# A change to a kernel

A Trainium2 kernel in raw Bass. Each change is traced through the code before it is run; then its result is given, and at the end why.

## The inputs

From the reference program:

~~~python
kernel_name = 'mk_adj_preln_d2_adj_r2_d24bcc'
_drawn_inputs = setup_inputs
def setup_inputs(seed: int=0):
    np.random.seed(seed)
    _w = jnp.asarray
    def _rec_inputs():
        import jax
        import jax.numpy as jnp
        _gk = jax.random.key(seed)
        x = -0.000929 + 1 * jax.random.normal(jax.random.fold_in(_gk, 1), (8192, 64), jnp.float32)
        _a = jax.random.bernoulli(jax.random.fold_in(_gk, 2), 0.000976562, (8192, 8192))
        _a = jnp.logical_or(_a, jnp.eye(8192, dtype=bool))
        _af = _a.astype(jnp.float32)
        _af = _af * jax.random.uniform(jax.random.fold_in(_gk, 3), (8192, 8192), jnp.float32, 0.05, 1)
        adj = _af
        return (x, adj)
    x, adj = _rec_inputs()
    def _L0_gnn_setup():
        import jax, jax.numpy as jnp
        import numpy as np
        P_DROP = 0.1
        key = jax.random.key(seed)
        k1, k2, k3 = jax.random.split(key, 3)
        N, D = (8192, 64)
        x = jax.random.normal(k1, (N, D), dtype=jnp.float32)
        adj = jax.random.uniform(k2, (N, N), dtype=jnp.float32)
        u = jax.random.uniform(k3, (N, D), dtype=jnp.float32)
        return {'x': x, 'adj': adj, 'u': u}
    _L0_gnn_all = _L0_gnn_setup()
    _L0_gnn_in = {k: v for k, v in _L0_gnn_all.items() if k in ('u',)}
    del _L0_gnn_all
    def _L1_gnn_setup():
        import jax, jax.numpy as jnp
        import numpy as np
        HOP = 2
        N = 8192
        HIDDEN = 64
        key = jax.random.key(seed)
        k1, k2, k3 = jax.random.split(key, 3)
        user_embs = jax.random.normal(k1, (N, HIDDEN), dtype=jnp.float32)
        adj = jax.random.uniform(k2, (N, N), dtype=jnp.float32)
        limit = float(np.sqrt(6.0 / (2 * HIDDEN + HIDDEN)))
        W = jax.random.uniform(k3, (HOP, 2 * HIDDEN, HIDDEN), dtype=jnp.float32, minval=-limit, maxval=limit)
        return {'user_embs': user_embs, 'adj': adj, 'W': W}
    _L1_gnn_all = _L1_gnn_setup()
    _L1_gnn_in = {k: v for k, v in _L1_gnn_all.items() if k in ('W',)}
    del _L1_gnn_all
    return {'x': x, 'adj': adj, 'L0_gnn_u': _L0_gnn_in['u'], 'L1_gnn_W': _L1_gnn_in['W']}
def setup_inputs(seed=0):
    import zlib
    import numpy as np
    out = dict(_drawn_inputs(seed))
    spreads = {}
    factors = {}
    for name, (base, spread) in spreads.items():
        noise = np.random.default_rng([zlib.crc32(name.encode()), seed]).standard_normal(out[name].shape)
        drawn = base * np.exp(spread * noise) if base else spread * noise
        out[name] = jnp.asarray(drawn.astype(out[name].dtype))
    for name, factor in factors.items():
        out[name] = (out[name] * factor).astype(out[name].dtype)
    return out
~~~

## The kernel

This version passes the check below. Lines that stand in the diff are not repeated here, as marked.

~~~python
from contextlib import ExitStack
import numpy as np
import concourse.bass as bass
from concourse import mybir
N, D = 8192, 64
P = 128
BLK = 512
NB = N // BLK
Q = BLK // P
# ... lines 10 to 15 stand in the diff
PT = KT // PRE
F32 = mybir.dt.float32
BF16 = mybir.dt.bfloat16
# ... lines 19 to 25 stand in the diff
        def bank(name, shape):
            return ctx.enter_context(nc.psum_tensor(name, shape, F32))
        def sem(name):
            return ctx.enter_context(nc.semaphore(name))
        ring = sb("ring", [P, SLOTS, Q * BLK])
        diag = sb("diag", [P, 2, Q * BLK])
        H = sb("H", [P, KT, 2 * D])
        X = sb("X", [P, KT, D])
# ... lines 34 to 46 stand in the diff
        wb = sb("wb", [D, 2, D])
        zeros = sb("zeros", [P, BLK], BF16)
        epsb = sb("epsb", [P, 1])
# ... lines 50 to 55 stand in the diff
        psZ = bank("psZ", [P, Q * D])
        slot_full = [sem(f"slot_full{k}") for k in range(SLOTS)]
        slot_free = [sem(f"slot_free{k}") for k in range(SLOTS)]
        diag_full, consts = sem("diag_full"), sem("consts")
        x_in = [sem(f"x_in{k}") for k in range(PRE)]
        u_in = [sem(f"u_in{k}") for k in range(PRE)]
# ... lines 62 to 79 stand in the diff
                sp.dma_start(X[:, k * PT:(k + 1) * PT, :],
                             x[:, k * PT * D:(k + 1) * PT * D]).then_inc(x_in[k], 16)
                if k >= 1:
                    sp.wait_ge(u_used, k)
                sp.dma_start(U_[:, :], u[:, k * PT * D:(k + 1) * PT * D]).then_inc(u_in[k], 16)
                if k == 0:
                    for s in range(SLOTS):
                        sp.dma_start(slot(s), adj[s]).then_inc(slot_full[s], 16)
            for s in range(SLOTS, NB):
                sp.wait_ge(slot_free[s % SLOTS], s // SLOTS)
                sp.dma_start(slot(s), adj[s]).then_inc(slot_full[s % SLOTS], 16)
            with sp.Fori(1, NB) as i:
# ... lines 92 to 115 stand in the diff
                nc.tensor.matmul(ps[:, :], zeros[:, 0:P], zeros[:, :], start=True, stop=False, skip_group_check=True)
            def one(ps, moving, h, start=False):
                for q in range(Q):
                    lo = D * (q % 2)
                    m = nc.tensor.matmul(ps[lo:lo + D, :], h(q), moving[:, q * BLK:(q + 1) * BLK],
                                         start=start and q < 2, stop=q >= Q - 2, skip_group_check=True)
                return m
            def two(ps, moving, h):
                for q in range(Q):
                    m = nc.tensor.matmul(ps[:, :], h(q), moving[:, q * BLK:(q + 1) * BLK],
                                         start=False, stop=q == Q - 1, skip_group_check=True)
                return m
            def left(j):
                return lambda q: H[:, Q * j + q, 0:D]
            def both(j):
                return lambda q: H[:, Q * j + q, :]
            def first_layer_rows():
                for q in range(Q):
                    c = slice(q * P, (q + 1) * P)
                    nc.tensor.matmul(psZ[:, q * D:(q + 1) * D], cat[:, c], eye2[:, :], start=True, stop=False)
                    m = nc.tensor.matmul(psZ[:, q * D:(q + 1) * D], fus[0:D, c], eye2[0:D, :], start=False, stop=True)
                m.then_inc(a_xp, 1)
            def transposes(src):
# ... lines 139 to 145 stand in the diff
                    m = nc.tensor.matmul(psZ[:, q * D:(q + 1) * D], hT[:, c], wb[:, hop, :], start=False, stop=True)
                return m
            pe.wait_ge(zero_ready, 1)
            pe.wait_ge(consts, 16 * 6)
            def row_a(i, first):
# ... lines 151 to 157 stand in the diff
                    if first:
                        if s % (NB // PRE) == 0:
                            pe.wait_ge(h0_ready, s // (NB // PRE) + 1)
                        pe.wait_ge(slot_full[s % SLOTS], 16 * (s // SLOTS + 1))
                        m = one(psU, slot(s), left(s))
                        m.then_inc(slot_free[s % SLOTS], 1)
                        continue
                    if s == 0:
                        first_layer_rows()
                    pe.wait_ge(slot_full[s % SLOTS], 16 * (USES * i + s // SLOTS + 1))
                    with pe.If(i < s + 1):
                        one(psU, slot(s), left(s)).then_inc(slot_free[s % SLOTS], 1)
                    with pe.Else():
                        pe.wait_ge(a_h1, s + 1)
                        two(psF, slot(s), both(s)).then_inc(slot_free[s % SLOTS], 1)
                nc.tensor.matmul(psU[:, 0:1], zeros[:, 0:P], zeros[:, 0:1], start=False, stop=True,
                                 skip_group_check=True).then_inc(a_done, 1)
            row_a(0, True)
            with pe.Fori(1, NB) as i:
                row_a(i, False)
# ... lines 178 to 240 stand in the diff
                                     ACT.Sqrt, bias=epsb[:, 0:1], scale=1.0 / D).then_inc(pre_std, 1)
# ... lines 242 to 270 stand in the diff
            def link(ins, base=0):
                count[0] += 1
                ins.then_inc(dchain, 1)
                dve.wait_ge(dchain, base + count[0])
            def norm(xin, xc, sq_, n, k0, base, var_sem, var_value, std_sem, h_out, last_sem):
                sum_, var, std, r, e, m = (st[:, j, k0:k0 + n] for j in range(6))
                wide = lambda a: a.unsqueeze(2).broadcast_to((P, n, D))
                link(nc.vector.tensor_reduce(sum_, xin, AX.X, ALU.add), base)
                link(nc.vector.tensor_scalar(m, sum_, 1.0 / D, None, ALU.mult), base)
                link(nc.vector.tensor_tensor(xc, xin, wide(m), ALU.subtract), base)
                link(nc.vector.tensor_tensor(sq_, xc, xc, ALU.mult), base)
                nc.vector.tensor_reduce(var, sq_, AX.X, ALU.add).then_inc(var_sem, 1)
                dve.wait_ge(std_sem, var_value)
                link(nc.vector.reciprocal(r, std), base)
                link(nc.vector.tensor_scalar(m, var, 1.0 / D, EPS, ALU.mult, ALU.add), base)
                link(nc.vector.tensor_tensor(e, r, r, ALU.mult), base)
                link(nc.vector.tensor_tensor(e, e, m, ALU.mult), base)
                link(nc.vector.tensor_scalar(e, e, -0.5, 1.5, ALU.mult, ALU.add), base)
                link(nc.vector.tensor_tensor(r, r, e, ALU.mult), base)
                return nc.vector.scalar_tensor_tensor(h_out, xc, 0.0, wide(r), ALU.max, ALU.mult)
            nc.vector.memset(zeros[:, :], 0.0).then_inc(zero_ready, 1)
            link(nc.vector.memset(epsb[:, :], EPS))
            link(nc.vector.memset(st[:, :, :], 0.0))
            for k in range(PRE):
                a, b = k * PT, (k + 1) * PT
                u3 = U_[:, :].rearrange("p (t d) -> p t d", d=D)
                s3 = sq[:, :].rearrange("p (t d) -> p t d", d=D)
                dve.wait_ge(x_in[k], 16)
                link(norm(X[:, a:b, :], H[:, a:b, 0:D], s3, PT, a, 0, pre_var, k + 1, pre_std, H[:, a:b, 0:D], None))
                dve.wait_ge(u_in[k], 16)
                link(nc.vector.tensor_scalar(s3, u3, float(np.float32(P_DROP)), float(np.float32(1.0) / np.float32(1.0 - P_DROP)),
                                             ALU.is_ge, ALU.mult))
                dve.sem_inc(u_used, 1)
                nc.vector.tensor_tensor(H[:, a:b, 0:D], H[:, a:b, 0:D], s3, ALU.mult).then_inc(h0_ready, 1)
            dve.wait_ge(h0_ready, PRE)
            base0 = count[0]
            per_row = 12
            with dve.Fori(0, NB) as i:
# ... lines 309 to 403 stand in the diff
    def tiles(a):
        return np.ascontiguousarray(np.asarray(a).reshape(KT, P, D).transpose(1, 0, 2)).reshape(P, KT * D)
    blocks = np.asarray(adj).reshape(NB, BLK, NB, Q, P).transpose(0, 2, 4, 3, 1)
    arrays = {
        "adj": np.ascontiguousarray(blocks).reshape(NB * NB, P, Q * BLK),
        "x": tiles(x),
        "u": tiles(L0_gnn_u),
        "w": np.ascontiguousarray(L1_gnn_W),
        "eye": np.eye(P, dtype=np.float32),
    }
# ... lines 414 to 420 stand in the diff
~~~

## The check

Each version is built for the chip and then run in the instruction-level simulator with its race detector on. The run must end, and the outputs must be finite and agree with the reference within bounds. A version can fail by a data race, a semaphore race, a deadlock, NaN or inf, wrong values, a read of memory that it has not written, or a refusal by the build. The simulator fills memory that was never written with NaN and refuses most reads of bytes that still belong to an earlier tile. The race detector takes semaphore waits and drains, with what follows from them, as order. Queue order serves between TensorE's matmuls and transposes, except in the row-tile case below; on another engine it does not order a compute instruction's write after an earlier compute instruction's read, whatever the distance. It also counts as data races, when nothing orders them, two engines on one PSUM bank and 32-partition quadrant, reads included; two matmuls from different row tiles of one tiling mode into one bank and quadrant; and two Pool instructions in which different Q7 cores both read or both write the same 16 partitions, the cores being counted from each operand's start partition. A wait on an engine's compute instruction covers its earlier compute instructions. Most reads of SBUF or PSUM bytes last written under another tensor's name are refused, padding included.

## Change 1, to the kernel above

~~~diff
--- before.py
+++ after.py
@@ -10,6 +10,8 @@
 KT = N // P
 SLOTS = 8
 USES = NB // SLOTS
+ITEMS = SLOTS // 2
+SETS = NB // ITEMS
 EPS = 1e-5
 P_DROP = 0.1
 PRE = 4
@@ -19,7 +21,12 @@
 ALU = mybir.AluOpType
 ACT = mybir.ActivationFunctionType
 AX = mybir.AxisListType
-def gnn_program(nc, adj, x, u, w, w_row, eye, out):
+def rows_in(a):
+    return ITEMS if a < SETS - 1 else ITEMS - 1
+def fours_before(a):
+    return sum(rows_in(c) * (c + 1) for c in range(a))
+ALL_FOURS = fours_before(SETS)
+def gnn_program(nc, adj, x, u, w, eye, out):
     with ExitStack() as ctx:
         def sb(name, shape, dt=F32):
             return ctx.enter_context(nc.sbuf_tensor(name, shape, dt))
@@ -34,13 +41,14 @@
         part = sb("part", [P, NB + 1, BLK])
         U_ = sb("U_", [P, PT * D])
         sq = sb("sq", [P, PT * D])
-        cat = sb("cat", [P, BLK])
-        fus = sb("fus", [P, BLK])
-        hT = sb("hT", [D, BLK])
+        cat2 = sb("cat2", [P, 2, BLK])
+        cat, fus = cat2[:, 0, :], cat2[:, 1, :]
+        hT = sb("hT", [D, 2, BLK])
         hs = sb("hs", [P, Q, D])
         h2s = sb("h2s", [P, Q, D])
         xs = sb("xs", [P, Q, D])
-        os_ = sb("os_", [P, Q, D])
+        xc = sb("xc", [P, Q, D])
+        col = sb("col", [P, Q, D])
         ident = sb("ident", [P, P])
         eye2 = sb("eye2", [P, D])
         wa = sb("wa", [P, 2, D])
@@ -50,6 +58,7 @@
         st = sb("st", [P, 8, KT])
         psU = bank("psU", [P, BLK])
         psF = bank("psF", [P, BLK])
+        psV = bank("psV", [P, BLK])
         psD1 = bank("psD1", [P, BLK])
         psD3 = bank("psD3", [P, BLK])
         psT = bank("psT", [D, BLK])
@@ -62,18 +71,38 @@
         u_used, h0_ready, pre_var, pre_std = sem("u_used"), sem("h0_ready"), sem("pre_var"), sem("pre_std")
         zero_ready = sem("zero_ready")
         dchain, settled = sem("dchain"), sem("settled")
-        a_done, a_u_out, a_f_out, a_part, a_xp = sem("a_done"), sem("a_u_out"), sem("a_f_out"), sem("a_part"), sem("a_xp")
+        a_done, a_u_out, a_f_out, a_part, a_xp = [sem(n) for n in ("a_done", "a_u_out", "a_f_out", "a_part", "a_xp")]
         a_var, a_std, a_x1, a_h1 = sem("a_var"), sem("a_std"), sem("a_x1"), sem("a_h1")
-        b_hs, b_d1, b_T, b_hT, b_cat0, b_done, b_cat, b_fout = [sem(n) for n in (
-            "b_hs", "b_d1", "b_T", "b_hT", "b_cat0", "b_done", "b_cat", "b_fout")]
+        b_hs, b_d1, b_T, b_hT, b_catlo, b_done, b_up, b_cat, b_fout = [sem(n) for n in (
+            "b_hs", "b_d1", "b_T", "b_hT", "b_catlo", "b_done", "b_up", "b_cat", "b_fout")]
         b_z, b_h2s, b_h2, b_d3, b_d3out = [sem(n) for n in ("b_z", "b_h2s", "b_h2", "b_d3", "b_d3out")]
-        c_hs, c_T, c_hT, c_done, c_cat, c_z, c_th, c_o, c_out, c_os = [sem(n) for n in (
-            "c_hs", "c_T", "c_hT", "c_done", "c_cat", "c_z", "c_th", "c_o", "c_out", "c_os")]
+        b_col, b_under, b_added = sem("b_col"), sem("b_under"), sem("b_added")
+        e_hs, e_T, e_hT, e_mm, e_cat, e_z, e_th, e_o, e_out = [sem(n) for n in (
+            "e_hs", "e_T", "e_hT", "e_mm", "e_cat", "e_z", "e_th", "e_o", "e_out")]
         block = ctx.enter_context(nc.Block())
         def settle(eng):
             eng.sem_inc(settled, 1)
         def slot(s):
             return ring[:, s % SLOTS, :]
+        def upper(eng, b, a, q, k, then, otherwise):
+            if q < a or k == 0:
+                return then()
+            with eng.If(b > k - 1):
+                then()
+            with eng.Else():
+                otherwise()
+        def under(eng, b, a, q, k, then, otherwise):
+            least = k + 2 - ITEMS * (a - q)
+            if least <= 0:
+                return then()
+            if least >= rows_in(a):
+                return otherwise()
+            with eng.If(b > least - 1):
+                then()
+            with eng.Else():
+                otherwise()
+        def fours(a, b):
+            return fours_before(a) + (a + 1) * b
         @block.sync
         def _(sp):
             for k in range(PRE):
@@ -92,24 +121,48 @@
                 for s in range(NB):
                     sp.wait_ge(slot_free[s % SLOTS], USES * i + s // SLOTS)
                     sp.dma_start(slot(s), adj[i * NB + s]).then_inc(slot_full[s % SLOTS], 16)
-            with sp.Fori(0, NB) as t:
-                for s in range(NB):
-                    with sp.If(t < s + 1):
-                        sp.wait_ge(slot_free[s % SLOTS], USES * (NB + t) + s // SLOTS)
-                        sp.sem_inc(slot_full[s % SLOTS], 16)
+            def load(k, use, block):
+                sp.wait_ge(slot_free[k], use)
+                settle(sp)
+                sp.dma_start(ring[:, k, :], block()).then_inc(slot_full[k], 16)
+            def skip(k, use):
+                sp.wait_ge(slot_free[k], use)
+                sp.sem_inc(slot_full[k], 16)
+            sp.dma_start(diag[:, 0, :], adj[NB * NB - 1]).then_inc(diag_full, 16)
+            for a in range(SETS):
+                with sp.Fori(0, rows_in(a)) as b:
+                    for q in range(a + 1):
+                        use = USES * NB + fours(a, b) + q
+                        for k in range(ITEMS):
+                            s = ITEMS * q + k
+                            upper(sp, b, a, q, k,
+                                  lambda: load(2 * k, use, lambda: adj[NB * NB - 1 - s - NB * (ITEMS * a + 1) - NB * b]),
+                                  lambda: skip(2 * k, use))
+                            under(sp, b, a, q, k,
+                                  lambda: load(2 * k + 1, use, lambda: adj[nc.s_assert_within(
+                                      NB * (NB - 1 - s) + NB - ITEMS * a - b, 0, NB * NB - 1,
+                                      skip_runtime_bounds_check_because="only rows with b > 0 get here where a is 0")]),
+                                  lambda: skip(2 * k + 1, use))
+                    sp.wait_ge(b_d3, ITEMS * a + 1 + b)
+                    settle(sp)
+                    where = NB * NB - 1 - (NB + 1) * (ITEMS * a + 1) - (NB + 1) * b
+                    with sp.If(b % 2 == 0):
+                        sp.dma_start(diag[:, 1, :], adj[where]).then_inc(diag_full, 16)
                     with sp.Else():
-                        sp.wait_ge(slot_free[s % SLOTS], USES * (NB + t) + s // SLOTS)
-                        settle(sp)
-                        sp.dma_start(slot(s), adj[NB * NB - 1 - s - t * NB]).then_inc(slot_full[s % SLOTS], 16)
-            with sp.Fori(0, NB) as t:
-                for s in range(NB):
-                    with sp.If(t < NB - 1 - s):
-                        sp.wait_ge(slot_free[s % SLOTS], USES * (2 * NB + t) + s // SLOTS)
-                        settle(sp)
-                        sp.dma_start(slot(s), adj[(NB - 1) * NB + s - t * NB]).then_inc(slot_full[s % SLOTS], 16)
-                    with sp.Else():
-                        sp.wait_ge(slot_free[s % SLOTS], USES * (2 * NB + t) + s // SLOTS)
-                        sp.sem_inc(slot_full[s % SLOTS], 16)
+                        sp.dma_start(diag[:, 0, :], adj[where]).then_inc(diag_full, 16)
+            def load_tail(r, j, use, row):
+                load((2 * r + j) % SLOTS, use, lambda: adj[NB * row + 1 - j])
+            base = USES * NB + ALL_FOURS
+            for j in range(2):
+                load_tail(0, j, base, NB - 1)
+            with sp.Fori(0, 3) as c:
+                for k in range(ITEMS):
+                    for j in range(2):
+                        load_tail(1 + k, j, base + (1 + k) // ITEMS + c, NB - 2 - k - ITEMS * c)
+            for j in range(2):
+                load_tail(13, j, base + 3, 2)
+            sp.wait_ge(slot_free[4], base + 3)
+            sp.dma_start(ring[:, 4, :], adj[NB]).then_inc(slot_full[4], 16)
         @block.tensor
         def _(pe):
             def open_bank(ps):
@@ -139,7 +192,7 @@
                 for q in range(Q):
                     m = nc.tensor.transpose(psT[:, q * P:(q + 1) * P], src[:, q, :], ident[:, :])
                 return m
-            def weights(hop):
+            def weights(hop, cat=cat, hT=hT[:, 0, :]):
                 for q in range(Q):
                     c = slice(q * P, (q + 1) * P)
                     nc.tensor.matmul(psZ[:, q * D:(q + 1) * D], cat[:, c], wa[:, hop, :], start=True, stop=False)
@@ -151,7 +204,6 @@
                 if not first:
                     pe.wait_ge(a_u_out, i)
                     pe.wait_ge(a_f_out, i)
-                    pe.wait_ge(a_part, i)
                 open_bank(psU)
                 open_bank(psF)
                 for s in range(NB):
@@ -178,63 +230,120 @@
             pe.wait_ge(a_u_out, NB)
             pe.wait_ge(a_f_out, NB)
             first_layer_rows()
-            pe.sem_inc(b_T, 1)
-            pe.wait_ge(diag_full, 32)
-            pe.wait_ge(a_part, NB)
-            with pe.Fori(0, NB) as t:
+            fixed = lambda h: lambda q: h[:, q, :]
+            def row_b(t, a=None, b=None):
                 pe.wait_ge(b_fout, t + 1)
                 open_bank(psF)
                 pe.wait_ge(b_hs, t + 1)
-                pe.wait_ge(diag_full, 16 * (t + 1))
-                pe.wait_ge(b_cat0, t + 1)
-                with pe.If(t % 2 == 0):
-                    one(psD1, diag[:, 0, :], lambda q: hs[:, q, :], start=True).then_inc(b_d1, 1)
-                with pe.Else():
-                    one(psD1, diag[:, 1, :], lambda q: hs[:, q, :], start=True).then_inc(b_d1, 1)
+                settle(pe)
                 transposes(hs).then_inc(b_T, 1)
-                for s in range(NB):
-                    pe.wait_ge(slot_full[s % SLOTS], 16 * (USES * (NB + t) + s // SLOTS + 1))
-                    with pe.If(t < s + 1):
-                        pe.sem_inc(slot_free[s % SLOTS], 1)
-                    with pe.Else():
-                        pe.wait_ge(b_h2, s + 2)
-                        two(psF, slot(s), both(NB - 1 - s)).then_inc(slot_free[s % SLOTS], 1)
+                for q in range(0 if a is None else a + 1):
+                    use = USES * NB + fours(a, b) + q
+                    for k in range(ITEMS):
+                        s = ITEMS * q + k
+                        item = ITEMS * (fours(a, b) + q) + k
+                        def right():
+                            pe.wait_ge(slot_full[2 * k], 16 * use + 16)
+                            pe.wait_ge(b_h2, s + 2)
+                            two(psF, ring[:, 2 * k, :], both(NB - 1 - s)).then_inc(slot_free[2 * k], 1)
+                        def below():
+                            if k == 0:
+                                pe.wait_ge(b_col, t)
+                            pe.wait_ge(slot_full[2 * k + 1], 16 * use + 16)
+                            pe.wait_ge(b_added, item + 1)
+                            m = one((psU, psV)[k % 2], ring[:, 2 * k + 1, :], fixed(col), start=True)
+                            m.then_inc(slot_free[2 * k + 1], 1)
+                            nc.tensor.matmul((psU, psV)[k % 2][:, 0:1], zeros[:, 0:P], zeros[:, 0:1], start=False, stop=True,
+                                             skip_group_check=True).then_inc(b_under, 1)
+                        def none_below():
+                            pe.wait_ge(b_added, item + 2)
+                            pe.sem_inc(b_under, 1)
+                            pe.sem_inc(slot_free[2 * k + 1], 1)
+                        upper(pe, b, a, q, k, right, lambda: pe.sem_inc(slot_free[2 * k], 1))
+                        under(pe, b, a, q, k, below, none_below)
                 nc.tensor.matmul(psF[:, 0:1], zeros[:, 0:P], zeros[:, 0:1], start=False, stop=True,
                                  skip_group_check=True).then_inc(b_done, 1)
-                with pe.If(t < 1):
+                pe.wait_ge(diag_full, 16 * t + 16)
+                if a is None:
+                    one(psD1, diag[:, 0, :], fixed(hs), start=True).then_inc(b_d1, 1)
                     pe.sem_inc(b_d3, 1)
-                with pe.Else():
-                    pe.wait_ge(b_d3out, t)
-                    with pe.If(t % 2 == 1):
-                        one(psD3, diag[:, 0, :], lambda q: h2s[:, q, :], start=True).then_inc(b_d3, 1)
-                    with pe.Else():
-                        one(psD3, diag[:, 1, :], lambda q: h2s[:, q, :], start=True).then_inc(b_d3, 1)
+                else:
+                    for last, (ps, h, there) in enumerate(((psD1, hs, b_d1), (psD3, h2s, b_d3))):
+                        if last:
+                            pe.wait_ge(b_d3out, t)
+                            pe.wait_ge(b_h2, t + 1)
+                        with pe.If(b % 2 == 0):
+                            one(ps, diag[:, 1 - last, :], fixed(h), start=True).then_inc(there, 1)
+                        with pe.Else():
+                            one(ps, diag[:, last, :], fixed(h), start=True).then_inc(there, 1)
                 pe.wait_ge(b_cat, t + 1)
+                pe.wait_ge(b_catlo, t + 1)
                 pe.wait_ge(b_hT, t + 1)
                 weights(0).then_inc(b_z, 1)
+            row_b(0)
+            for a in range(SETS):
+                with pe.Fori(0, rows_in(a)) as b:
+                    row_b(b + ITEMS * a + 1, a, b)
+            base = USES * NB + ALL_FOURS
+            def row_tail(r, k, use):
+                ps = (psU, psV)[k % 2]
+                for j in range(2):
+                    m = (2 * k + j) % SLOTS
+                    pe.wait_ge(slot_full[m], 16 * use + 16)
+                    if j == 0:
+                        pe.wait_ge(e_cat, r + 1)
+                    else:
+                        pe.wait_ge(b_h2, NB + 1)
+                    for q in range(Q):
+                        lo = D * (q % 2)
+                        x = nc.tensor.matmul(ps[lo:lo + D, :], left(1 - j)(q), ring[:, m, q * BLK:(q + 1) * BLK],
+                                             start=j == 0 and q < 2, stop=j == 1 and q >= 2, skip_group_check=True)
+                    x.then_inc(slot_free[m], 1)
+                nc.tensor.matmul(ps[:, 0:1], zeros[:, 0:P], zeros[:, 0:1], start=False, stop=True,
+                                 skip_group_check=True).then_inc(e_mm, 1)
+            def turn_tail(r):
+                pe.wait_ge(e_hT, r + 1)
+                pe.wait_ge(e_hs, r + 1)
+                settle(pe)
+                transposes(hs).then_inc(e_T, 1)
+            def out_tail(r, k):
+                pe.wait_ge(e_cat, r + 3)
+                pe.wait_ge(e_hT, r + 2)
+                pe.wait_ge(e_th, r + 1)
+                settle(pe)
+                weights(1, cat2[:, k % 2, :], hT[:, k % 2, :]).then_inc(e_z, 1)
+            pe.sem_inc(e_T, 1)
+            row_tail(0, 0, base)
+            turn_tail(0)
             pe.wait_ge(b_d3out, NB)
-            pe.wait_ge(b_h2, NB + 1)
-            one(psD3, diag[:, (NB - 1) % 2, :], lambda q: h2s[:, q, :], start=True).then_inc(b_d3, 1)
-            with pe.Fori(0, NB) as t:
-                pe.wait_ge(c_cat, t + 1)
-                open_bank(psU)
-                for s in range(NB):
-                    pe.wait_ge(slot_full[s % SLOTS], 16 * (USES * (2 * NB + t) + s // SLOTS + 1))
-                    with pe.If(t < NB - 1 - s):
-                        pe.wait_ge(b_h2, NB + 1 - s)
-                        one(psU, slot(s), left(s)).then_inc(slot_free[s % SLOTS], 1)
-                    with pe.Else():
-                        pe.sem_inc(slot_free[s % SLOTS], 1)
-                nc.tensor.matmul(psU[:, 0:1], zeros[:, 0:P], zeros[:, 0:1], start=False, stop=True,
-                                 skip_group_check=True).then_inc(c_done, 1)
-                pe.wait_ge(c_hs, t + 1)
-                settle(pe)
-                transposes(hs).then_inc(c_T, 1)
-                pe.wait_ge(c_cat, t + 2)
-                pe.wait_ge(c_hT, t + 1)
-                weights(1).then_inc(c_z, 1)
+            one(psD3, diag[:, (NB - 1) % 2, :], fixed(h2s), start=True).then_inc(b_d3, 1)
+            with pe.Fori(0, 3) as c:
+                for k in range(1, 1 + ITEMS):
+                    r = ITEMS * c + k
+                    row_tail(r, k, c + base + k // ITEMS)
+                    turn_tail(r)
+                    out_tail(r - 1, k - 1)
+            row_tail(13, 1, base + 3)
+            turn_tail(13)
+            out_tail(12, 0)
+            pe.wait_ge(slot_full[4], 16 * (base + 4))
+            pe.wait_ge(e_cat, 14 + 1)
+            one(psU, ring[:, 4, :], left(0), start=True).then_inc(slot_free[4], 1)
+            nc.tensor.matmul(psU[:, 0:1], zeros[:, 0:P], zeros[:, 0:1], start=False, stop=True,
+                             skip_group_check=True).then_inc(e_mm, 1)
+            turn_tail(14)
+            out_tail(13, 1)
+            turn_tail(15)
+            out_tail(14, 0)
+            out_tail(15, 1)
         @block.scalar
         def _(act):
+            act.dma_start(ident[:, :], eye).then_inc(consts, 16)
+            act.dma_start(eye2[0:D, :], eye[0:D, 0:D]).then_inc(consts, 16)
+            act.dma_start(eye2[D:P, :], eye[0:D, 0:D]).then_inc(consts, 16)
+            act.dma_start(wa[0:D, :, :], w[:, 0:D, :].rearrange("k r c -> r k c")).then_inc(consts, 16)
+            act.dma_start(wa[D:P, :, :], w[:, 0:D, :].rearrange("k r c -> r k c")).then_inc(consts, 16)
+            act.dma_start(wb[:, :, :], w[:, D:2 * D, :].rearrange("k r c -> r k c")).then_inc(consts, 16)
             for k in range(PRE):
                 act.wait_ge(pre_var, k + 1)
                 nc.scalar.activation(st[:, 2, k * PT:(k + 1) * PT], st[:, 1, k * PT:(k + 1) * PT],
@@ -242,29 +351,41 @@
             with act.Fori(0, NB) as i:
                 act.wait_ge(a_done, i + 1)
                 nc.scalar.activation(cat[:, :], psU[:, :], ACT.Copy).then_inc(a_u_out, 1)
-                nc.scalar.activation(fus[0:D, :], psF[0:D, :], ACT.Copy).then_inc(a_f_out, 1)
                 act.wait_ge(a_var, i + 1)
                 nc.scalar.activation(st[:, 2, 0:Q], st[:, 1, 0:Q], ACT.Sqrt, bias=epsb[:, 0:1],
                                      scale=1.0 / D).then_inc(a_std, 1)
             act.wait_ge(a_xp, NB)
-            act.sem_inc(b_cat0, 1)
-            with act.Fori(0, NB) as t:
-                act.wait_ge(b_T, t + 2)
-                nc.scalar.activation(hT[:, :], psT[:, :], ACT.Copy).then_inc(b_hT, 1)
+            def row_b(t):
+                act.wait_ge(b_T, t + 1)
+                nc.scalar.activation(hT[:, 0, :], psT[:, :], ACT.Copy).then_inc(b_hT, 1)
                 act.wait_ge(b_d1, t + 1)
-                nc.scalar.activation(cat[:, :], psD1[:, :], ACT.Copy).then_inc(b_cat0, 1)
-                act.wait_ge(b_z, t + 1)
+                nc.scalar.activation(cat[0:D, :], psD1[0:D, :], ACT.Copy).then_inc(b_catlo, 1)
                 act.wait_ge(b_h2, t + 1)
                 act.wait_ge(b_d3, t + 1)
+                act.wait_ge(b_z, t + 1)
                 nc.scalar.activation(h2s[:, :, :], psZ[:, :].rearrange("p (q d) -> p q d", d=D),
                                      ACT.Tanh).then_inc(b_h2s, 1)
             with act.Fori(0, NB) as t:
-                act.wait_ge(c_T, t + 1)
-                nc.scalar.activation(hT[:, :], psT[:, :], ACT.Copy).then_inc(c_hT, 1)
-                act.wait_ge(c_z, t + 1)
-                act.wait_ge(c_o, t + 1)
+                row_b(t)
+            def turn_tail(r, k):
+                act.wait_ge(e_T, r + 2)
+                nc.scalar.activation(hT[:, k % 2, :], psT[:, :], ACT.Copy).then_inc(e_hT, 1)
+            def out_tail(r):
+                act.wait_ge(e_o, r + 1)
+                act.wait_ge(e_z, r + 1)
                 nc.scalar.activation(xs[:, :, :], psZ[:, :].rearrange("p (q d) -> p q d", d=D),
-                                     ACT.Tanh).then_inc(c_th, 1)
+                                     ACT.Tanh).then_inc(e_th, 1)
+            act.sem_inc(e_hT, 1)
+            act.sem_inc(e_th, 1)
+            turn_tail(0, 0)
+            with act.Fori(0, 7) as c:
+                for k in range(1, 3):
+                    r = 2 * c + k
+                    turn_tail(r, k)
+                    out_tail(r - 1)
+            turn_tail(15, 1)
+            out_tail(14)
+            out_tail(15)
         @block.vector
         def _(dve):
             count = [0]
@@ -309,95 +430,137 @@
                 count[0] = 0
                 base = base0 + per_row * i
                 dve.wait_ge(a_done, i + 1)
-                nc.vector.tensor_copy(part[D:P, bass.ds(i, 1), :], psF[D:P, :].unsqueeze(1)).then_inc(a_part, 1)
+                dve.wait_ge(a_part, i + 1)
+                nc.vector.tensor_copy(fus, psF[:, :]).then_inc(a_f_out, 1)
                 dve.wait_ge(a_xp, i + 1)
                 rows = X[:, bass.ds(Q * i, Q), :]
                 link(nc.vector.tensor_tensor(xs[:, :, :], psZ[:, :].rearrange("p (q d) -> p q d", d=D), rows, ALU.add), base)
-                link(norm(xs[:, :, :], os_[:, :, :], h2s[:, :, :], Q, 0, base, a_var, i + 1, a_std,
+                link(norm(xs[:, :, :], xc[:, :, :], h2s[:, :, :], Q, 0, base, a_var, i + 1, a_std,
                           H[:, bass.ds(Q * i, Q), D:2 * D], None), base)
                 settle(dve)
                 nc.vector.tensor_copy(rows, xs[:, :, :]).then_inc(a_h1, 1)
                 assert count[0] == per_row
             base0 += per_row * NB
             dve.wait_ge(a_h1, NB)
+            dve.wait_ge(a_part, NB + 1)
             dve.sem_inc(b_fout, 1)
             dve.sem_inc(b_h2, 1)
-            per_row = 2
-            with dve.Fori(0, NB) as t:
-                count[0] = 0
-                base = base0 + per_row * t
+            dve.sem_inc(b_added, 2)
+            high = cat[D:P, :].unsqueeze(1)
+            def end_row_b(t, first=False):
                 own = bass.ds(NB - 1 - t, 1)
-                up = cat[D:P, :].unsqueeze(1)
-                dve.wait_ge(b_cat0, t + 2)
+                dve.wait_ge(b_done, t + 1)
                 settle(dve)
-                link(nc.vector.tensor_tensor(up, up, part[D:P, own, :], ALU.add), base)
-                dve.wait_ge(b_done, t + 1)
-                nc.vector.tensor_tensor(up, psF[D:P, :].unsqueeze(1), up, ALU.add).then_inc(b_cat, 1)
-                link(nc.vector.tensor_copy(part[0:D, own, :], psF[0:D, :].unsqueeze(1)), base)
-                dve.sem_inc(b_fout, 1)
-                with dve.If(t < 1):
+                nc.vector.tensor_tensor(high, psF[D:P, :].unsqueeze(1), part[D:P, own, :], ALU.add).then_inc(b_up, 1)
+                nc.vector.tensor_copy(part[0:D, own, :], psF[0:D, :].unsqueeze(1)).then_inc(b_fout, 1)
+                dve.wait_ge(b_up, t + 1)
+                dve.wait_ge(b_d1, t + 1)
+                nc.vector.tensor_tensor(high, psD1[D:P, :].unsqueeze(1), high, ALU.add).then_inc(b_cat, 1)
+                if first:
                     dve.sem_inc(b_d3out, 1)
-                with dve.Else():
+                else:
                     dve.wait_ge(b_d3, t + 1)
+                    dve.wait_ge(b_fout, t + 1)
                     settle(dve)
-                    below = bass.ds(NB - t, 1)
-                    lo = part[0:D, below, :]
+                    before = bass.ds(NB - t, 1)
+                    lo = part[0:D, before, :]
                     nc.vector.tensor_tensor(lo, psD3[0:D, :].unsqueeze(1), lo, ALU.add)
-                    nc.vector.tensor_copy(part[D:P, below, :], psD3[D:P, :].unsqueeze(1)).then_inc(b_d3out, 1)
+                    nc.vector.tensor_copy(part[D:P, before, :], psD3[D:P, :].unsqueeze(1)).then_inc(b_d3out, 1)
                 dve.wait_ge(b_h2s, t + 1)
+                settle(dve)
                 nc.vector.tensor_copy(H[:, bass.ds(Q * (NB - 1) - Q * t, Q), 0:D], h2s[:, :, :]).then_inc(b_h2, 1)
-                assert count[0] == per_row
+            end_row_b(0, True)
+            for a in range(SETS):
+                with dve.Fori(0, rows_in(a)) as b:
+                    for q in range(a + 1):
+                        for k in range(ITEMS):
+                            s = ITEMS * q + k
+                            item = ITEMS * (fours(a, b) + q) + k
+                            def add():
+                                dve.wait_ge(b_under, item + 1)
+                                dve.wait_ge(b_added, item + 1)
+                                nc.vector.tensor_tensor(part[:, NB - 1 - s, :], (psU, psV)[k % 2][:, :],
+                                                        part[:, NB - 1 - s, :], ALU.add).then_inc(b_added, 1)
+                            def no_add():
+                                dve.wait_ge(b_under, item + 1)
+                                dve.sem_inc(b_added, 1)
+                            under(dve, b, a, q, k, add, no_add)
+                    end_row_b(b + ITEMS * a + 1)
+            dve.sem_inc(e_cat, 2)
+            dve.sem_inc(e_o, 1)
+            dve.wait_ge(b_added, 2 + ITEMS * ALL_FOURS)
+            def sum_tail(r, k):
+                dve.wait_ge(e_mm, r + 1)
+                settle(dve)
+                nc.vector.tensor_tensor(cat2[:, k % 2, :].unsqueeze(1), (psU, psV)[k % 2][:, :].unsqueeze(1),
+                                        part[:, bass.ds(NB - 1 - r, 1), :], ALU.add).then_inc(e_cat, 1)
+            def out_tail(r):
+                dve.wait_ge(e_th, r + 2)
+                settle(dve)
+                rows = X[:, bass.ds(Q * (NB - 1) - Q * r, Q), :]
+                nc.vector.tensor_tensor(rows, xs[:, :, :], rows, ALU.add).then_inc(e_o, 1)
+            sum_tail(0, 0)
             dve.wait_ge(b_d3, NB + 1)
-            link(nc.vector.tensor_tensor(part[0:D, 0, :], psD3[0:D, :], part[0:D, 0, :], ALU.add), base0 + per_row * NB - per_row)
-            link(nc.vector.tensor_copy(part[D:P, 0, :], psD3[D:P, :]), base0 + per_row * NB - per_row)
-            dve.sem_inc(b_d3out, 1)
-            dve.sem_inc(c_cat, 1)
-            dve.sem_inc(c_o, 1)
-            with dve.Fori(0, NB) as t:
-                own = bass.ds(NB - 1 - t, 1)
-                dve.wait_ge(c_done, t + 1)
-                settle(dve)
-                nc.vector.tensor_tensor(cat[:, :].unsqueeze(1), psU[:, :].unsqueeze(1), part[:, own, :], ALU.add).then_inc(c_cat, 1)
-                dve.wait_ge(c_th, t + 1)
-                dve.wait_ge(c_os, t + 1)
-                nc.vector.tensor_tensor(os_[:, :, :], xs[:, :, :], X[:, bass.ds(Q * (NB - 1) - Q * t, Q), :],
-                                        ALU.add).then_inc(c_o, 1)
+            nc.vector.tensor_tensor(part[0:D, 0, :], psD3[0:D, :], part[0:D, 0, :], ALU.add)
+            nc.vector.tensor_copy(part[D:P, 0, :], psD3[D:P, :]).then_inc(b_d3out, 1)
+            with dve.Fori(0, 7) as c:
+                for k in range(1, 3):
+                    r = 2 * c + k
+                    sum_tail(r, k)
+                    out_tail(r - 1)
+            dve.wait_ge(b_d3out, NB + 1)
+            dve.wait_ge(e_z, 14)
+            nc.vector.tensor_copy(cat2[:, 1, :], part[:, 0, :]).then_inc(e_cat, 1)
+            out_tail(14)
+            out_tail(15)
         @block.gpsimd
         def _(pool):
-            pool.dma_start(ident[:, :], eye).then_inc(consts, 16)
-            pool.dma_start(eye2[0:D, :], eye[0:D, 0:D]).then_inc(consts, 16)
-            pool.dma_start(eye2[D:P, :], eye[0:D, 0:D]).then_inc(consts, 16)
-            pool.dma_start(wa[0:D, :, :], w[:, 0:D, :].rearrange("k r c -> r k c")).then_inc(consts, 16)
-            pool.dma_start(wa[D:P, :, :], w[:, 0:D, :].rearrange("k r c -> r k c")).then_inc(consts, 16)
-            pool.dma_start(wb[:, :, :], w[:, D:2 * D, :].rearrange("k r c -> r k c")).then_inc(consts, 16)
-            for t in range(2):
-                pool.dma_start(diag[:, t, :], adj[(NB - 1 - t) * (NB + 1)]).then_inc(diag_full, 16)
+            pool.sem_inc(a_part, 1)
+            with pool.Fori(0, NB) as i:
+                pool.wait_ge(a_f_out, i + 1)
+                settle(pool)
+                nc.gpsimd.tensor_copy(part[D:P, bass.ds(i, 1), :], fus[D:P, :].unsqueeze(1)).then_inc(a_part, 1)
+            pool.wait_ge(a_part, NB + 1)
             pool.wait_ge(a_h1, NB)
-            own = lambda t, lo: H[:, bass.ds(Q * (NB - 1) - Q * t, Q), lo:lo + D]
-            nc.gpsimd.tensor_copy(hs[:, :, :], own(0, D)).then_inc(b_hs, 1)
-            pool.wait_ge(b_T, 2)
-            nc.gpsimd.tensor_copy(hs[:, :, :], own(1, D)).then_inc(b_hs, 1)
-            with pool.Fori(1, NB - 1) as t:
-                pool.wait_ge(b_T, t + 2)
+            nc.gpsimd.tensor_copy(hs[:, :, :], H[:, Q * (NB - 1):, D:2 * D]).then_inc(b_hs, 1)
+            def h2_of_column(a, b):
+                first = nc.s_assert_within(Q * (NB - ITEMS * a) - Q * b, 0, Q * (NB - 1),
+                                           skip_runtime_bounds_check_because="only rows with b > 1 get here where a is 0")
+                pool.wait_ge(b_under, ITEMS * fours(a, b))
+                pool.wait_ge(b_h2, b + ITEMS * a + 1)
                 settle(pool)
-                nc.gpsimd.tensor_copy(hs[:, :, :], own(t + 1, D)).then_inc(b_hs, 1)
-                pool.wait_ge(b_d3, t + 1)
+                nc.gpsimd.tensor_copy(col[:, :, :], H[:, bass.ds(first, Q), 0:D]).then_inc(b_col, 1)
+            for a in range(SETS):
+                with pool.Fori(0, rows_in(a)) as b:
+                    t = b + ITEMS * a + 1
+                    pool.wait_ge(b_d1, t)
+                    settle(pool)
+                    nc.gpsimd.tensor_copy(hs[:, :, :], H[:, bass.ds(Q * (NB - 1) - Q * t, Q), D:2 * D]).then_inc(b_hs, 1)
+                    if a:
+                        h2_of_column(a, b)
+                    else:
+                        with pool.If(b > 1):
+                            h2_of_column(a, b)
+                        with pool.Else():
+                            pool.sem_inc(b_col, 1)
+            def h2_of(r):
+                nc.gpsimd.tensor_copy(hs[:, :, :], H[:, bass.ds(Q * (NB - 1) - Q * r, Q), 0:D]).then_inc(e_hs, 1)
+            def store(r):
+                pool.wait_ge(e_o, r + 2)
                 settle(pool)
-                with pool.If(t % 2 == 1):
-                    pool.dma_start(diag[:, 0, :], adj[(NB - 2) * (NB + 1) - (NB + 1) * t]).then_inc(diag_full, 16)
-                with pool.Else():
-                    pool.dma_start(diag[:, 1, :], adj[(NB - 2) * (NB + 1) - (NB + 1) * t]).then_inc(diag_full, 16)
-            pool.wait_ge(b_T, NB + 1)
-            pool.sem_inc(c_os, 1)
+                pool.dma_start(out[NB - 1 - r], X[:, bass.ds(Q * (NB - 1) - Q * r, Q), :]
+                               .rearrange("p q d -> p (q d)")).then_inc(e_out, 16)
+            pool.wait_ge(b_d1, NB)
+            nc.gpsimd.tensor_copy(hs[:, :, :], H[:, Q * (NB - 1):, 0:D]).then_inc(e_hs, 1)
             pool.wait_ge(b_h2, NB + 1)
-            with pool.Fori(0, NB) as t:
-                nc.gpsimd.tensor_copy(hs[:, :, :], H[:, bass.ds(Q * (NB - 1) - Q * t, Q), 0:D]).then_inc(c_hs, 1)
-                pool.wait_ge(c_o, t + 2)
+            with pool.Fori(1, NB) as r:
+                pool.wait_ge(e_T, r + 1)
                 settle(pool)
-                pool.dma_start(out[NB - 1 - t], os_[:, :, :].rearrange("p q d -> p (q d)")).then_inc(c_out, 16)
-                pool.wait_ge(c_out, 16 * (t + 1))
-                pool.sem_inc(c_os, 1)
-            pool.wait_ge(c_out, 16 * NB)
+                h2_of(r)
+                store(r - 1)
+            pool.wait_ge(e_o, NB + 1)
+            pool.dma_start(out[0], X[:, 0:Q, :].rearrange("p q d -> p (q d)")).then_inc(e_out, 16)
+            pool.wait_ge(e_out, 16 * NB)
 def kernel(x, adj, L0_gnn_u, L1_gnn_W):
     import concourse.bacc as bacc
     from concourse.bass_utils import run_bass_kernel_spmd
@@ -414,7 +577,7 @@
     nc = bacc.Bacc("TRN2", target_bir_lowering=False, num_devices=1)
     ins = {k: nc.dram_tensor(f"{k}_dram", a.shape, F32, kind="ExternalInput").ap() for k, a in arrays.items()}
     out = nc.dram_tensor("out_dram", (NB, P, Q * D), F32, kind="ExternalOutput").ap()
-    gnn_program(nc, ins["adj"], ins["x"], ins["u"], ins["w"], None, ins["eye"], out)
+    gnn_program(nc, ins["adj"], ins["x"], ins["u"], ins["w"], ins["eye"], out)
     r = run_bass_kernel_spmd(nc, [{f"{k}_dram": a for k, a in arrays.items()}], core_ids=[0])
     got = r.results[0]["out_dram"]
     return np.asarray(got).reshape(NB, P, Q, D).transpose(0, 2, 1, 3).reshape(N, D)
~~~

### Trace

1. Hunks in order.
- Constants: `ITEMS` = 4, `SETS` = 4; `rows_in` = 4,4,4,3; `fours_before` = 0,4,12,24; `ALL_FOURS` = 36.
- SBUF: `cat`, `fus` become halves of `cat2`; `hT` doubled; `os_` replaced by `xc`, `col`. New bank `psV`.
- Semaphores: `b_catlo`, `b_up`, `b_col`, `b_under`, `b_added`, `e_*` replace `b_cat0`, `c_*`.
- Helpers `upper`, `under`, `fours`.
- SP: phases B and C merged; even slots carry "right" blocks, odd slots "below" blocks; `diag` loads move here; tail loads.
- PE: `a_part` wait dropped; `row_b`, tail functions.
- ACT: constant DMAs; `fus` copy removed; tail.
- DVE: `fus` copy, `end_row_b`, `add`, tail.
- Pool: `part` copy, `hs`, `col`, stores.

2. Space. PSUM: psU, psF, psV, psD1, psD3, psT, psZ are 7 banks of 8. SBUF grows by 2 KiB (`hT`) and 1 KiB (`col`). Total in KiB: ring 64, diag 16, H 32, X 16, part 34, U_ 4, sq 4, cat2 4, hT 4, five small tiles 5, the rest about 5: about 188, far under 208.

3. Phase A. Can DVE overwrite `fus` while Pool reads it? `dve.wait_ge(a_part, i + 1)`: Pool pre-increments once, so value i+1 means copy i-1 finished. PE's `first_layer_rows` reads `fus[0:D]` after `a_f_out >= i`; the next DVE write follows `a_done >= i+1`, a later matmul. psU is read by ACT only, psF by DVE only. The dropped `a_part` wait guarded DVE's psF read, now carried by `a_f_out`. Pool's copy reads and writes partitions 64 to 127 with the same start. `cat2` is written in full under its own name before its first read.

4. Predicates. Row t = 4a+1+b. `upper` with q = a, k > 0 takes `then` when b >= k, that is s < t. `under` with q = a has least = k+2, so s <= t-2. At a = 0, b = 2 (t = 3): k = 0 only, although s = 1 satisfies s <= t-2? Correction: the condition b >= k+2-4(a-q) is s <= 4a+b-2 = t-3. Row 3: s = 0, block row 15, column 16-0-2... index `NB - ITEMS*a - b` = 14... for b = 2 that is 14 = NB+1-t, i.e. 17-3. `col` copies `first` = 4·(16-b) = tile column 14. They agree. So row t multiplies column 17-t against block rows 15-s > 17-t, that is s < t-2. Rows 3..15 cover columns 14..2; the tail covers columns 1 and 0. Column 17-t of h2 was written by `end_row_b(t-2)`, which makes `b_h2` = t; Pool waits `b_h2 >= b+4a+1` = t. Covered.

5. `least >= rows_in(a)` returns `otherwise`: a = 0, k = 2,3; a = 3, q = 3, k >= 1. For a = 3, q = 2, k = 3: least = 1, s = 11, needs t >= 14, b >= 1. Consistent.

6. Does `add` meet `part[15-s]` already finished? `part[before]` for block 17-t+1 and above: `end_row_b(t')` finishes block 16-t' with psD3. Row t adds to blocks >= 18-t, finished at t' = t-2 or earlier. Order on DVE: `b_d3out` is not waited by DVE in these rows, but PE waited `b_d3out >= t-1` in row t-1, incremented by the copy of `end_row_b(t-2)`, and `b_under` follows from PE. Consecutive adds to one block in rows t and t+1: `add` waits `b_added >= item+1`, which with the pre-increment of 2 means item-2 done; the earlier add is at least 4 items back, and each no_add increments only after `b_under`. `none_below` waits `b_added >= item+2`, so all earlier adds are done before a sequencer increment. Closed.

7. Even-slot skips on PE. `upper(pe, ..., right, lambda: pe.sem_inc(slot_free[2 * k], 1))` has no wait on `slot_full`; the removed code had `pe.wait_ge(slot_full...)` before both branches. Run slot 2 (k = 1), a = 0. After phase A, `slot_free[2]` = 32 and use = 32 + b.
- Row 1 (b = 0): skipped. SP: `wait_ge(slot_free[2], 32)`, then `sem_inc(slot_full[2], 16)`. PE: `sem_inc(slot_free[2])` gives 33.
- Is PE's increment ordered after SP's wait for 32? PE's preceding waits in row 1 are `b_fout`, `b_hs`, slot_full[0] >= 528 (SP's load for k = 0, before the k = 1 wait), `b_h2` and `b_added`. Nothing from SP after that wait. So the increment to 33 is unordered with SP's wait >= 32, but that wait is first met by the 32nd increment on every schedule, all earlier increments being from PE in order.
- Row 2 loads slot 2 after `slot_free >= 33`. Is increment 33 after 32? The Trainium skill, PSUM page, states a sequencer increment can fire while earlier matmuls are in flight. Increment 32 is a phase A matmul, complete through `a_u_out >= NB`.

8. The same question in later sets. a = 1, b = 0, q = 1, k = 1: `sem_inc(slot_free[2])` follows `two(...).then_inc(slot_free[2], 1)` of q = 0, k = 1 in the same row (use 36, then 37). What lies between? q = 0, k = 3: least = 1, b = 0, so `none_below` waits `b_added >= item+2`: DVE's add of k = 2, which waited `b_under` from the dummy matmul issued after `right` k = 1 and k = 2. So the slot 2 and slot 4 matmuls are complete. Slot 6: `right` q = 0, k = 3, then none_below items. Item k = 3's wait covers only the add of k = 2, whose matmul precedes `right` k = 3. Items q = 1, k = 0,1,2 are all `none_below`, chained through sequencer increments and `no_add`. No wait covers `right` q = 0, k = 3 before `sem_inc(slot_free[6])` at q = 1, k = 3.

9. Numbers, row 5, slot 6. `slot_free[6]` = 36 on entry. The matmul group of q = 0 adds one, the sequencer skip of q = 1 adds one. SP's `skip(6, 37)` waits >= 37: either increment can meet it. Its consequence is `slot_full[6]` += 16 only; the next `load` waits >= 38 and needs both, so the bytes stay safe. The wait itself is still met by two unordered increments. PE's sequencer reaches the skip after a few semaphore round trips, while two groups of four fp32 N = 512 matmuls may still be running. No `settle(pe)` stands between them; it only increments `settled` in any case.

10. The old code had the same slot used at s and s+8 with a skip, but waited `slot_full` first, which SP raised only after `slot_free`; that line ordered them and is gone. `none_below` is ordered by `b_added`: the previous odd-slot matmul precedes its dummy matmul.

11. Remaining places, briefly. `diag`: SP waits `b_d3 >= t`, then loads the buffer row t-1's psD3 read; psD1 and psD3 pick buffers t%2 and (t-1)%2. psD1 is read by ACT on partitions 0 to 63 and DVE on 64 to 127, different quadrants. Tail slot counts: even and odd slots both reach 68 = `base`; slot 4 ends at wait 16·72 after three loop loads and one more. `e_z >= 14` guards `cat2[:, 1]` against `out_tail(13)`. `row_tail(0)` writes psU after `e_cat >= 1`, raised by DVE before its `b_added` wait; the last real psU add (item 142) is covered by `none_below` of item 143.

12. Weighing. Indices, counts and data order hold where traced. The one fault is the sequencer increment of `slot_free[6]` in row 5, unordered with the matmul increment before it, so SP's wait for 37 is ambiguous. It does not corrupt data, and the forecast is a semaphore race; whether the detector reports it may depend on the order in which the increments land.

Verdict before the run: it fails with a semaphore race (chance of passing: 30 in 100).

### Result

The version failed with a semaphore race.

~~~text
SemaphoreRace: PE (I-2215) increments semaphore 114:slot_free6 from 37 to 38 and is not ordered after SP (I-573)'s wait for it >= 37, which can be met by PE (I-2091) (incremented it to 37) and also by this update: on hardware the wait may pass after either.
~~~

## Trying a fix

Steps 8 and 9 found it: in row 5, `slot_free[6]` gets 37 from `right` (I-2091) and 38 from the sequencer skip (I-2215), unordered with SP's wait for 37 (I-573). The skip must first wait on `slot_full`, which SP raises after that wait.

~~~diff
--- before.py
+++ after.py
@@ -260,5 +260,8 @@
                             pe.sem_inc(b_under, 1)
                             pe.sem_inc(slot_free[2 * k + 1], 1)
-                        upper(pe, b, a, q, k, right, lambda: pe.sem_inc(slot_free[2 * k], 1))
+                        def none_right():
+                            pe.wait_ge(slot_full[2 * k], 16 * use + 16)
+                            pe.sem_inc(slot_free[2 * k], 1)
+                        upper(pe, b, a, q, k, right, none_right)
                         under(pe, b, a, q, k, below, none_below)
                 nc.tensor.matmul(psF[:, 0:1], zeros[:, 0:P], zeros[:, 0:1], start=False, stop=True,
~~~

SP's `skip` waits for `use` before raising `slot_full` to 16 * use + 16, so the skip's increment now follows that wait in every row. SP and PE visit items in the same order, so no deadlock is expected. The odd slots' `none_below` is already ordered by `b_added`, whose additions follow the dummy matmuls. The remaining risk is a fault later in the rows or the tail, which the first message would have hidden. Chance of passing: 81 in 100.

The patched version passed the check.

The run confirms that waiting on `slot_full` in `none_right` removes the reported race, and that nothing behind it fails the check; the patched version was not run on a chip. The patch cures the fault for the check. It gives up only the freedom of PE's skip to run ahead of SP, also at even slots whose order already held. The odd slots' `none_below` stays as it was and passed in the same run.

## Why change 1 failed

The rule is the check's: an increment that a wait for at least a count did not count, and by which the wait can also be met, has to be ordered after that wait, or after the increments that it counted. The Trainium skill's PSUM page gives the reason: a sequencer increment can fire while earlier matmuls are in flight. Before the change, one `slot_full` wait stood ahead of both branches. The data stay safe without it, since the next `load` needs both increments.

On a chip. Only the checker objects to this; by the code and the pages no harm to the result on a chip follows (not run).

The trace in hindsight. The forecast was right. Steps 8 to 10 decided it, and they hold: they name slot 6, row 5 and SP's wait for 37.

Step 4's "so s <= t-2" is false; the bound is s <= t-3, corrected in the same step.

Step 11's "the last real psU add (item 142)" is false: in the last four (items 140 to 143) only k = 0 adds, so it is item 140, still covered by the later `none_below` waits.

The result settles step 12's doubt: the detector reports the pair. It did not stop first at step 7's slot 2 increment to 33. Step 12's "The one fault" in row 5 is too narrow: rows 9 and 13, the other rows with b = 0 after a = 0, skip slot 6 at q = a after a matmul group at q = a - 1 in the same way. The patched version covers them with the same line. Step 5's list is incomplete: a = 1, q = 1 and a = 2, q = 2 also return `otherwise` for k = 2,3.

To carry over. When a ring slot's free semaphore is raised by `then_inc` on a matmul in one branch and by a bare `sem_inc` in the skip branch, check that the skip branch still waits on the slot's full semaphore, or that another wait or an explicit drain orders it after the matmul. Run by hand the first trip in which a used turn is followed by a skipped turn on the same slot.
